# A change to a kernel

A Trainium2 kernel in raw Bass for eight cores. Each change is traced through the code before it is run; then its result is given, and at the end why.

## The inputs

From the reference program:

~~~python
kernel_name = 'mk_recurrent_d1_jaxref_r4_e6d03b'
_drawn_inputs = setup_inputs
def setup_inputs(seed: int=0):
    np.random.seed(seed)
    _w = jnp.asarray
    def _L0_attn_setup():
        import jax, jax.numpy as jnp
        import numpy as np
        B, S, D = (8, 512, 256)
        key = jax.random.key(seed)
        k1, k2, k3, k4 = jax.random.split(key, 4)
        x = jax.random.normal(k1, (B, S, D), dtype=jnp.float32)
        W0 = jax.random.normal(k2, (D, D), dtype=jnp.float32) / jnp.sqrt(jnp.float32(D))
        Wkv = jax.random.normal(k3, (2 * D, D), dtype=jnp.float32) / jnp.sqrt(jnp.float32(D))
        bkv = jax.random.normal(k4, (2 * D,), dtype=jnp.float32) * 0.01
        eta = jnp.float32(0.1)
        return {'x': x, 'W0': W0, 'Wkv': Wkv, 'bkv': bkv, 'eta': eta}
    _L0_attn_in = _L0_attn_setup()
    def _L0_ffn_setup():
        import jax, jax.numpy as jnp
        import numpy as np
        HIDDEN = 256
        NUM_EXPERTS = 16
        TOP_K = 6
        EPS = 1e-10
        key = jax.random.key(seed)
        k1, k2, k3, k4 = jax.random.split(key, 4)
        tokens = jax.random.normal(k1, (4, 512, HIDDEN), dtype=jnp.float32)
        bound = 1.0 / np.sqrt(HIDDEN)
        router_w = jax.random.uniform(k2, (NUM_EXPERTS, HIDDEN), jnp.float32, -bound, bound)
        router_b = jax.random.uniform(k3, (NUM_EXPERTS,), jnp.float32, -bound, bound)
        expert_w = jax.random.normal(k4, (NUM_EXPERTS, HIDDEN, HIDDEN), dtype=jnp.float32) / np.sqrt(HIDDEN)
        return {'tokens': tokens, 'router_w': router_w, 'router_b': router_b, 'expert_w': expert_w}
    _L0_ffn_in = _L0_ffn_setup()
    _d = {'L0_attn_x': _L0_attn_in['x'], 'L0_attn_W0': _L0_attn_in['W0'], 'L0_attn_Wkv': _L0_attn_in['Wkv'], 'L0_attn_bkv': _L0_attn_in['bkv'], 'L0_attn_eta': _L0_attn_in['eta'], 'L0_ffn_router_w': _L0_ffn_in['router_w'], 'L0_ffn_router_b': _L0_ffn_in['router_b'], 'L0_ffn_expert_w': _L0_ffn_in['expert_w']}
    _x0 = _d['L0_attn_x']
    _d['L0_attn_x'] = jax.random.normal(jax.random.fold_in(jax.random.key(seed), 1), (8, 1024, 256), dtype=_x0.dtype)
    del _x0
    return _d
def setup_inputs(seed=0):
    import zlib
    import numpy as np
    out = dict(_drawn_inputs(seed))
    spreads = {}
    factors = {'L0_attn_bkv': 200.0}
    for name, (base, spread) in spreads.items():
        noise = np.random.default_rng([zlib.crc32(name.encode()), seed]).standard_normal(out[name].shape)
        drawn = base * np.exp(spread * noise) if base else spread * noise
        out[name] = jnp.asarray(drawn.astype(out[name].dtype))
    for name, factor in factors.items():
        out[name] = (out[name] * factor).astype(out[name].dtype)
    return out
~~~

## The kernel

This version passes the check below. Parts that the changes do not touch are left out, as marked.

~~~python
import concourse.bass as bass
from concourse import mybir
from contextlib import ExitStack
FP32 = mybir.dt.float32
FP16 = mybir.dt.float16
INT32 = mybir.dt.int32
ALU = mybir.AluOpType
ACT = mybir.ActivationFunctionType
AX = mybir.AxisListType
P = 128
CORES = 8
BATCH, STEPS, D = 8, 1024, 256
COLS = D // CORES
CHUNKS = STEPS * BATCH // P
CHUNK_STEPS = P // BATCH
HALVES = D // P
EXPERTS, TOP_K = 16, 6
VR = COLS + EXPERTS
LN_EPS, EPS = 1e-5, 1e-10
X_SCALE = 256.0
W_TOP = 16384.0
EXPONENT = 0x7F800000
MAGIC = 0x5F3759DF
LOWEST = -3.4028234663852886e38
GROUP = 4
PAIRS = 48
GROUP_SPANS = [(n, n + GROUP) for n in range(0, PAIRS, GROUP)] + [(n, n + 2) for n in range(PAIRS, CHUNKS, 2)]
GROUPS = len(GROUP_SPANS)
GROUP_OF = [g for g, (a, b) in enumerate(GROUP_SPANS) for _ in range(a, b)]
GROUP_END = [b - 1 for _, b in GROUP_SPANS]
NORM_GROUPS = [(0, 2), (2, 8)] + [(n, n + 8) for n in range(8, CHUNKS, 8)]
NEWTON_STEPS = 3
EARLY_OPS = 3 * NEWTON_STEPS
EARLY_NORMS = 2
NORM_GROUP_OF = [n for n, (a, b) in enumerate(NORM_GROUPS) for _ in range(a, b)]
NORM, TURN, GRAM, SQUARE, PROD4 = 5, 4, 3, 2, 1
EXPERT_ITER = [j + (j < CHUNKS - 1) for j in range(CHUNKS)]
MARKED, CHOSEN, GATES = 1, 2, 3
GATE_ITER = [max(GROUP_END[GROUP_OF[j]] + GATES, j + (GROUP + GATES - 1 if j < PAIRS - GROUP else
                                                      GATES + 2 if j < PAIRS else GATES + 1))
             for j in range(CHUNKS)]
DIRECT = CHUNKS - 2
SUM_ITER = [GATE_ITER[j] + (j < DIRECT) for j in range(CHUNKS)]
SILU_ITER = [SUM_ITER[j] + 1 for j in GROUP_END]
BESIDE = [CHUNKS - 5, CHUNKS - 3]
LAST_ITER = CHUNKS - 1
STATS_ITER = [0 if j < 14 else 1 if j < 16 else j // GROUP * GROUP - 14 + j % GROUP // 2 for j in range(CHUNKS)]
X_RING = 8
Z_RING = 10
S_RING = 6
G_RING = 3
E_BANKS = 2
N2T = P - 16
FULL_M = 72
def program(nc, x_in, state_in, expert_in, bias_in, out):
    ctx = ExitStack()
    with ctx:
        def sb(name, shape, dt=FP32):
            return ctx.enter_context(nc.sbuf_tensor(name, shape, dt))
        def pb(name, shape):
            return ctx.enter_context(nc.psum_tensor(name, shape, FP32))
        def sem(name):
            return ctx.enter_context(nc.semaphore(name))
# ... lines 64 to 72 left out
        neg_g = sb("neg_g", [P, 1])
        ident = sb("ident", [P, P])
# ... lines 75 to 97 left out
        xs = sb("xs", [P, X_RING, D])
# ... lines 99 to 103 left out
        m4 = sb("m4", [P, 2, P])
        prod4 = sb("prod4", [P, 2, 64])
        prod8 = sb("prod8", [P, 2, 32])
        s0 = sb("s0", [P, S_RING, P])
        rvl = sb("rvl", [P, CHUNKS, COLS + VR + 2])
        err = sb("err", [P, CHUNKS, COLS])
        top = sb("top", [P, CHUNKS, 8])
        shift_l = sb("shift_l", [P, G_RING, GROUP, EXPERTS])
        ex = sb("ex", [P, G_RING, GROUP, EXPERTS])
        rest = sb("rest", [P, G_RING, GROUP, EXPERTS + 2])
        sel = sb("sel", [P, G_RING, GROUP, EXPERTS])
        sel_u = sb("sel_u", [P, G_RING, GROUP, EXPERTS])
        ex_sum = sb("ex_sum", [P, G_RING, GROUP])
# ... lines 117 to 133 left out
        sg = sb("sg", [P, G_RING, GROUP, COLS])
        result = z_sum
        t_bank = pb("t_bank", [P, HALVES, D])
        gram_bank = pb("gram_bank", [P, 512])
        power_bank = pb("power_bank", [P, 512])
        factor_bank = pb("factor_bank", [P, 512])
        eighth_bank = pb("eighth_bank", [P, 512])
        chain_bank = pb("chain_bank", [P, 512])
        e_bank = [pb(f"e_bank{n}", [P, EXPERTS, COLS]) for n in range(E_BANKS)]
        t_ps = t_bank[:, :, 0:P]
        gram_ps = gram_bank[:, 0:P]
        sq_w, p4_w, p4s_w = P - 16, P - 32, P - 16
        n2_ps, m2_ps = power_bank[0:sq_w, 0:sq_w], power_bank[:, P:P + sq_w]
        p4_ps = power_bank[:, 2 * P:2 * P + p4_w]
        p4s_ps, prod4_ps = factor_bank[:, 0:p4s_w], factor_bank[:, p4s_w:p4s_w + 96]
        eighth_ps, prod12_ps = eighth_bank[0:FULL_M, 0:64], eighth_bank[0:FULL_M, 32:64]
        prod8_ps = eighth_bank[0:64, 0:64]
        mem_ps, err_ps = chain_bank[:, 0:COLS + VR], chain_bank[:, P:P + COLS]
        grad_ps = chain_bank[:, 2 * P:2 * P + HALVES * COLS]
        norm_ps = e_bank[E_BANKS - 1][:, 0, 0:EXPERTS]
        x_parts = NORM_GROUPS
        x_loaded = [sem(f"x_loaded{n}") for n in range(len(x_parts))]
        w_loaded = sem("w_loaded")
        small_loaded = sem("small_loaded")
        stored = sem("stored")
# ... lines 159 to 162 left out
        masks_scaled = sem("masks_scaled")
# ... lines 164 to 186 left out
        m1_ready = sem("m1_ready")
# ... lines 188 to 196 left out
        prod4_kept = sem("prod4_kept")
        s4_ready = sem("s4_ready")
        prod8_done = sem("prod8_done")
        eighths_ready = sem("eighths_ready")
        prod12_done = sem("prod12_done")
        s0_ready = sem("s0_ready")
        mem_done = sem("mem_done")
        resid_ready = sem("resid_ready")
        err_done = sem("err_done")
        err_ready = sem("err_ready")
        grad_done = sem("grad_done")
        state_ready = sem("state_ready")
        experts_done = sem("experts_done")
        experts_ready = sem("experts_ready")
        gated = sem("gated")
        gated_beside = sem("gated_beside")
        paired = sem("paired")
# ... lines 214 to 229 left out
        state = state_vr[:, :, 0:COLS]
        resid, value = rvl[:, :, 0:COLS], rvl[:, :, COLS:2 * COLS]
        logit, marked_logit = rvl[:, :, 2 * COLS:COLS + VR], rvl[:, :, 2 * COLS:]
        ROUTE, GUESS, NEWTON = 9, 5, 4 * NEWTON_STEPS
        def of(g):
            return slice(*GROUP_SPANS[g])
        def size(g):
            return GROUP_SPANS[g][1] - GROUP_SPANS[g][0]
        def end(g):
            return GROUP_SPANS[g][1]
        def chunk(j):
            return 0 <= j < CHUNKS
        G56, G58, G60, G62 = range(GROUPS - 4, GROUPS)
        def gated_by_vector(j):
            return j + 1 - sum(n <= j for n in BESIDE)
        def experts_at(k):
            return [j for j in range(CHUNKS) if EXPERT_ITER[j] == k]
        def group_after(k, lag):
            return [g for g in range(GROUPS) if GROUP_END[g] + lag == k]
# ... lines 249 to 280 left out
            def scaled_weights(h):
                pool.wait_ge(scale_step, 7)
                wide = w_scale[:].unsqueeze(2).broadcast_to([P, EXPERTS, COLS])
                nc.gpsimd.tensor_tensor(w_sq[:, h], w_raw[:, h], wide, ALU.mult).then_inc(w_scaled, 1)
            def low_weights(h):
                pool.wait_ge(w_scaled, h + 1)
                pool.wait_ge(w_high, h + 1)
                nc.gpsimd.tensor_tensor(w_lo[:, h], w_sq[:, h], w_hi[:, h], ALU.subtract).then_inc(w_low, 1)
# ... lines 289 to 308 left out
            def low_part(j):
                pool.wait_ge(xt_ready, 2 * (j + 1))
                r = j % X_RING
                nc.gpsimd.tensor_tensor(xt_lo[:, r].rearrange("p h t -> p (h t)"), xt[:, r].rearrange("p h t -> p (h t)"),
                                        xt_hi[:, r].rearrange("p h t -> p (h t)"), ALU.subtract).then_inc(lo_ready, 1)
            def first_factor(j):
                pool.wait_ge(m1_ready, j + 1)
                if j >= S_RING:
                    pool.wait_ge(err_done, j - S_RING + 1)
                nc.gpsimd.affine_select(out=s0[:, j % S_RING, :], in_=m1[:, j % 2, 1, :], compare_op=ALU.not_equal,
                                        fill=1.0, base=0, pattern=[[-1, P]],
                                        channel_multiplier=1).then_inc(first_ready, 1)
            def gate_beside(j):
                pool.wait_ge(experts_ready, j + 1)
                pool.wait_ge(gate_ready, GROUP_OF[j] + 1)
                pool.wait_ge(paired, j - 2)
                nc.gpsimd.tensor_tensor(prod[:, j % 3], z_raw[:, j % Z_RING],
                                        gate[:, j, :].unsqueeze(2).broadcast_to([P, EXPERTS, COLS]),
                                        ALU.mult).then_inc(gated_beside, 1)
# ... lines 328 to 339 left out
            def shift_logits(g):
                pool.wait_ge(top_ready, end(g))
                if g >= G_RING:
                    pool.wait_ge(ex_ready, g - G_RING + 1)
                nc.gpsimd.tensor_tensor(shift_l[:, g % G_RING, 0:size(g)], logit[:, of(g), :],
                                        top[:, of(g), 0:1].broadcast_to([P, size(g), EXPERTS]),
                                        ALU.subtract).then_inc(shifted_l, 1)
            def unscaled_choice(g):
                pool.wait_ge(route[g % G_RING], ROUTE * (g // G_RING) + 1)
                if g >= G_RING:
                    pool.wait_ge(gate_ready, g - G_RING + 1)
                nc.gpsimd.tensor_tensor(sel_u[:, g % G_RING, 0:size(g)], sel[:, g % G_RING, 0:size(g)],
                                        unscale[:].unsqueeze(1).broadcast_to([P, size(g), EXPERTS]),
                                        ALU.mult).then_inc(sel_scaled, 1)
            def before_silu(g):
                pool.wait_ge(summed, end(g))
                pool.wait_ge(eps_ready, g + 1)
                if g >= G_RING:
                    pool.wait_ge(silu_ready, g - G_RING + 1)
                nc.gpsimd.tensor_tensor(z[:, g % G_RING, 0:size(g)], z_sum[:, of(g), :],
                                        eps_term[:, of(g)].unsqueeze(2).broadcast_to([P, size(g), COLS]),
                                        ALU.add).then_inc(z_ready, 1)
            def readout(g):
                pool.wait_ge(err_ready, end(g))
                if g >= G_RING:
                    pool.wait_ge(sg_ready, g - G_RING + 1)
                nc.gpsimd.tensor_tensor(y[:, g % G_RING, 0:size(g)], err[:, of(g), :], value[:, of(g), :],
                                        ALU.add).then_inc(y_ready, 1)
            def output(g):
                pool.wait_ge(sg_ready, g + 1)
                nc.gpsimd.tensor_tensor(result[:, of(g), :], sg[:, g % G_RING, 0:size(g)], x_all[:, of(g), 0:COLS],
                                        ALU.add).then_inc(out_ready, 1)
# ... lines 372 to 426 left out
        def _(act):
# ... lines 428 to 430 left out
            def weight_squares():
                act.wait_ge(w_loaded, 16)
                nc.scalar.activation(w_sq[:].rearrange("p h e c -> p (h e c)"),
                                     w_raw[:].rearrange("p h e c -> p (h e c)"), ACT.Square).then_inc(w_squared, 1)
            def normalize(j):
                act.wait_ge(shift_ready, NORM_GROUP_OF[j] + 1)
                if NORM_GROUP_OF[j] < EARLY_NORMS:
                    act.wait_ge(early_rstd, NORM_GROUP_OF[j] + 1)
                if j >= X_RING:
                    act.wait_ge(grad_done, j - X_RING + 1)
                nc.scalar.activation(xs[:, j % X_RING, :], x_all[:, j, :], ACT.Identity, bias=shift[:, j:j + 1],
                                     scale=rstd[:, j:j + 1]).then_inc(xn_ready, 1)
            def experts_out(j):
                act.wait_ge(experts_done, j + 1)
                if j >= Z_RING:
                    act.wait_ge(gated, j - Z_RING + 1)
                nc.scalar.activation(z_raw[:, j % Z_RING], e_bank[j % E_BANKS][:], ACT.Copy).then_inc(experts_ready, 1)
            def turned_out(j):
                act.wait_ge(turned, j + 1)
                r = j % X_RING
                if j >= X_RING:
                    act.wait_ge(experts_done, j - X_RING + 1)
                    act.wait_ge(mem_done, j - X_RING + 1)
                nc.scalar.activation(xt_hi[:, r], t_ps, ACT.Copy).then_inc(xt_ready, 1)
                nc.scalar.activation(xt[:, r], t_ps, ACT.Copy).then_inc(xt_ready, 1)
            def squares_out(j):
                act.wait_ge(sq_done, j + 1)
                if j >= 2:
                    act.wait_ge(p4_done, j - 1)
                nc.scalar.activation(m2[0:sq_w, j % 2, P:P + sq_w], n2_ps, ACT.Copy).then_inc(n2_ready, 1)
            def turned_squares_out(j):
                act.wait_ge(sq_turned, j + 1)
                nc.scalar.activation(m2[:, j % 2, 0:sq_w], m2_ps, ACT.Copy).then_inc(m2_ready, 1)
            def fourths_out(j):
                act.wait_ge(p4_done, j + 1)
                if j >= 2:
                    act.wait_ge(prod12_done, j - 1)
                nc.scalar.activation(m4[:, j % 2, 0:p4_w], p4_ps, ACT.Copy).then_inc(m4_ready, 1)
            def product4_out(j):
                act.wait_ge(prod4_done, j + 1)
                if j >= 2:
                    act.wait_ge(prod8_done, j - 1)
                nc.scalar.activation(prod4[0:96, j % 2, :], prod4_ps[0:96, 32:96], ACT.Copy).then_inc(prod4_kept, 1)
            def eighths_out(j):
                act.wait_ge(prod8_done, j + 1)
                if j >= 2:
                    act.wait_ge(prod12_done, j - 1)
                nc.scalar.activation(prod8[0:64, j % 2, :], prod8_ps[:, 32:64], ACT.Copy).then_inc(eighths_ready, 1)
            def error_out(j):
                act.wait_ge(err_done, j + 1)
                nc.scalar.activation(err[:, j, :], err_ps, ACT.Copy).then_inc(err_ready, 1)
            def exponent(g):
                act.wait_ge(shifted_l, g + 1)
                if g >= G_RING:
                    act.wait_ge(route[g % G_RING], ROUTE * (g // G_RING - 1) + 3)
                nc.scalar.activation(ex[:, g % G_RING, 0:size(g)], shift_l[:, g % G_RING, 0:size(g)], ACT.Exp).then_inc(ex_ready, 1)
            def tanh(g):
                if g < G62:
                    act.wait_ge(z_ready, g + 1)
                else:
                    act.wait_ge(last_z_ready, 1)
                if g >= G_RING:
                    act.wait_ge(silu_ready, g - G_RING + 1)
                nc.scalar.activation(th[:, g % G_RING, 0:size(g)], z[:, g % G_RING, 0:size(g)], ACT.Tanh, scale=0.5).then_inc(th_ready, 1)
            weight_squares()
            normalize(0)
            normalize(1)
            turned_out(0)
            turned_out(1)
            act.wait_ge(zeros_ready, 5)
            squares_out(0)
            turned_squares_out(0)
# ... lines 503 to 506 left out
            normalize(2)
            eighths_out(0)
            fourths_out(1)
            turned_out(2)
            normalize(3)
            product4_out(1)
            error_out(0)
            eighths_out(1)
            turned_out(3)
            squares_out(2)
            turned_squares_out(2)
            normalize(4)
            normalize(5)
            fourths_out(2)
            turned_out(4)
            for k in range(1, LAST_ITER):
                if chunk(k + TURN):
                    turned_out(k + TURN)
                if chunk(k + PROD4):
                    product4_out(k + PROD4)
                if chunk(k):
                    error_out(k)
                if chunk(k + SQUARE):
                    squares_out(k + SQUARE)
                if chunk(k + NORM):
                    normalize(k + NORM)
                if chunk(k + SQUARE):
                    turned_squares_out(k + SQUARE)
                if chunk(k + PROD4):
                    eighths_out(k + PROD4)
                for g in group_after(k, MARKED):
                    exponent(g)
                for j in experts_at(k):
                    experts_out(j)
                if chunk(k + SQUARE):
                    fourths_out(k + SQUARE)
                for g in range(GROUPS):
                    if SILU_ITER[g] == k:
                        tanh(g)
            error_out(CHUNKS - 1)
            exponent(G62)
# ... lines 548 to 553 left out
        def _(dve):
            steps = [0]
            def link(ins):
                steps[0] += 1
                ins.then_inc(setup_step, 1)
                dve.wait_ge(setup_step, steps[0])
            def scaled_masks():
                dve.wait_ge(small_loaded, 32)
                link(nc.vector.tensor_scalar(neg_g[:], bias_eta[:, VR:], -2.0 / (BATCH * D * X_SCALE * X_SCALE), None,
                                             ALU.mult))
                dve.wait_ge(masks_ready, 2)
                nc.vector.tensor_scalar(masks[:], masks[:], neg_g[:], None, ALU.mult).then_inc(masks_scaled, 1)
            def first_state():
                w0, w_value = state_raw[:, :, 0:COLS], state_raw[:, :, COLS:2 * COLS]
                nc.vector.tensor_scalar(state_vr[:, :, COLS:], state_raw[:, :, COLS:], 1.0 / X_SCALE, None,
                                        ALU.mult).then_inc(vr_ready, 1)
                link(nc.vector.tensor_tensor(w0, w0, w_value, ALU.subtract))
                nc.vector.tensor_scalar(state, w0, 1.0 / X_SCALE, None, ALU.mult).then_inc(state_ready, 1)
                nc.vector.tensor_scalar(signed_bias[:, 0:COLS], bias_eta[:, 0:COLS], -1.0, None,
                                        ALU.mult).then_inc(bias_ready, 1)
                nc.vector.tensor_copy(signed_bias[:, COLS:], bias_eta[:, 0:VR]).then_inc(bias_ready, 1)
# ... lines 575 to 589 left out
            def scaled_deviations(n):
                c = slice(*NORM_GROUPS[n])
                dve.wait_ge(early_newton, EARLY_OPS * (n + 1))
                nc.vector.tensor_scalar(rstd[:, c], unscaled_rstd[:, c], X_SCALE, None, ALU.mult).then_inc(early_rstd, 1)
                nc.vector.scalar_tensor_tensor(out=shift[:, c], in0=neg_mean[:, c], scalar=X_SCALE,
                                               in1=unscaled_rstd[:, c], op0=ALU.mult,
                                               op1=ALU.mult).then_inc(shift_ready, 1)
            def weight_norms():
                dve.wait_ge(w_squared, 1)
                nc.vector.tensor_reduce(sq_part[:], w_sq[:].rearrange("p h e c -> p e h c"), AX.XY,
                                        ALU.add).then_inc(sq_ready, 1)
# ... lines 601 to 621 left out
            def high_weights(h):
                dve.wait_ge(scale_step, 7)
                wide = w_scale[:].unsqueeze(2).broadcast_to([P, EXPERTS, COLS])
                nc.vector.tensor_tensor(w_hi[:, h], w_raw[:, h], wide, ALU.mult).then_inc(w_high, 1)
            def statistics(j):
                dve.wait_ge(x_loaded[[a <= j < b for a, b in x_parts].index(True)], 16)
                if j >= 8:
                    dve.wait_ge(mv_ready, j - 7)
                nc.vector.bn_stats(stats[:, j % 8, :], x_all[:, j, :]).then_inc(stats_ready, 1)
            def mean_and_variance(j):
                dve.wait_ge(stats_ready, j + 1)
                nc.vector.bn_aggr(mv[:, j, :], stats[:, j % 8, :]).then_inc(mv_ready, 1)
            def guesses(n):
                c, base = slice(*NORM_GROUPS[n]), GUESS * n
                dve.wait_ge(mv_ready, NORM_GROUPS[n][1])
                nc.vector.tensor_scalar(vare[:, c], mv[:, c, 1], LN_EPS, None, ALU.add).then_inc(guess_step, 1)
                nc.vector.tensor_scalar(neg_half_v[:, c], mv[:, c, 1], LN_EPS, -0.5, ALU.add,
                                        ALU.mult).then_inc(guess_step, 1)
                nc.vector.tensor_scalar(neg_mean[:, c], mv[:, c, 0], -1.0, None, ALU.mult).then_inc(guess_step, 1)
                dve.wait_ge(guess_step, base + 1)
                nc.vector.tensor_scalar(half_bits[:, c], vare[:, c].bitcast(INT32), 1, None,
                                        ALU.logical_shift_right).then_inc(guess_step, 1)
                dve.wait_ge(guess_step, base + 4)
                nc.vector.tensor_scalar(root[0][:, c].bitcast(INT32), half_bits[:, c], -1.0, float(MAGIC), ALU.mult,
                                        ALU.add).then_inc(guess_step, 1)
            def masked_gram(j):
                dve.wait_ge(gram_done, j + 1)
                if j == 0:
                    dve.wait_ge(masks_scaled, 1)
                if j >= 2:
                    dve.wait_ge(sq_done, j - 1)
                    dve.wait_ge(first_ready, j - 1)
                nc.vector.tensor_tensor(m1[:, j % 2], gram_ps.unsqueeze(1).broadcast_to([P, 2, P]), masks[:],
                                        ALU.mult).then_inc(m1_ready, 1)
            def top_logits(j):
                dve.wait_ge(resid_ready, j + 1)
                nc.vector.max(top[:, j, :], logit[:, j, :]).then_inc(top_ready, 1)
            def second_factor(j):
                dve.wait_ge(p4_done, j + 1)
                r = j % S_RING
                nc.vector.tensor_tensor(s0[0:112, r, 16:P], s0[0:112, r, 16:P], p4s_ps[0:112, :],
                                        ALU.add).then_inc(s2_ready, 1)
            def third_factor(j):
                dve.wait_ge(prod4_kept, j + 1)
                r = j % S_RING
                nc.vector.tensor_tensor(s0[0:96, r, 32:P], s0[0:96, r, 32:P], prod4_ps[0:96, :],
                                        ALU.add).then_inc(s4_ready, 1)
            def fourth_factor(j):
                dve.wait_ge(prod12_done, j + 1)
                r = j % S_RING
                nc.vector.tensor_tensor(s0[0:64, r, 64:P], s0[0:64, r, 64:P], prod8_ps,
                                        ALU.add).then_inc(s0_ready, 1)
            def residual(j):
                dve.wait_ge(mem_done, j + 1)
                if j == 0:
                    dve.wait_ge(bias_ready, 2)
                nc.vector.tensor_tensor(rvl[:, j, 0:COLS + VR], mem_ps, signed_bias[:], ALU.add).then_inc(resid_ready, 1)
            def update(j):
                dve.wait_ge(grad_done, j + 1)
                dve.wait_ge(state_ready, j + 1)
                nc.vector.scalar_tensor_tensor(out=state, in0=grad_ps.rearrange("p (h c) -> p h c", h=HALVES),
                                               scalar=neg_g[:], in1=state, op0=ALU.mult,
                                               op1=ALU.add).then_inc(state_ready, 1)
            def gate_experts(j):
                dve.wait_ge(experts_ready, j + 1)
                dve.wait_ge(gate_ready, GROUP_OF[j] + 1)
                if 3 <= j < DIRECT + 3:
                    dve.wait_ge(paired, j - 2)
                if j >= DIRECT + 3:
                    dve.wait_ge(summed, j - 2)
                nc.vector.tensor_tensor(prod[:, j % 3], z_raw[:, j % Z_RING],
                                        gate[:, j, :].unsqueeze(2).broadcast_to([P, EXPERTS, COLS]),
                                        ALU.mult).then_inc(gated, 1)
            def sum_experts(j):
                if j < DIRECT:
                    dve.wait_ge(paired, j + 1)
                    terms = pair[:, j % 3]
                else:
                    dve.wait_ge(gated, gated_by_vector(j))
                    terms = prod[:, j % 3]
                nc.vector.tensor_reduce(z_sum[:, j, :], terms.rearrange("p e c -> p c e"), AX.X,
                                        ALU.add).then_inc(summed, 1)
            def mark(g):
                dve.wait_ge(top_ready, end(g))
                nc.vector.memset(top[:, of(g), TOP_K:8], LOWEST).then_inc(marked, 1)
            def replace(j):
                g = GROUP_OF[j]
                dve.wait_ge(marked, g + 1)
                if g >= G_RING:
                    dve.wait_ge(route[g % G_RING], ROUTE * (g // G_RING - 1) + 1)
                nc.vector.match_replace(rest[:, g % G_RING, j - GROUP_SPANS[g][0], :], top[:, j, :], marked_logit[:, j, :],
                                        LOWEST).then_inc(replaced, 1)
            def choose(g):
                r, n = g % G_RING, size(g)
                dve.wait_ge(replaced, end(g))
                dve.wait_ge(ex_ready, g + 1)
                if g >= G_RING:
                    dve.wait_ge(sel_scaled, g - G_RING + 1)
                nc.vector.scalar_tensor_tensor(out=sel[:, r, 0:n], in0=rest[:, r, 0:n, 0:EXPERTS], scalar=LOWEST,
                                               in1=ex[:, r, 0:n], op0=ALU.is_equal, op1=ALU.mult).then_inc(route[g % G_RING], 1)
            def both_sums(g):
                r, n = g % G_RING, size(g)
                dve.wait_ge(route[g % G_RING], ROUTE * (g // G_RING) + 1)
                nc.vector.tensor_reduce(sel_sum[:, r, 0:n], sel[:, r, 0:n], AX.X, ALU.add).then_inc(route[g % G_RING], 1)
                nc.vector.tensor_reduce(ex_sum[:, r, 0:n], ex[:, r, 0:n], AX.X, ALU.add).then_inc(route[g % G_RING], 1)
            def denominator(g):
                r, n = g % G_RING, size(g)
                dve.wait_ge(route[g % G_RING], ROUTE * (g // G_RING) + 3)
                nc.vector.scalar_tensor_tensor(out=denom[:, r, 0:n], in0=ex_sum[:, r, 0:n], scalar=EPS,
                                               in1=sel_sum[:, r, 0:n], op0=ALU.mult, op1=ALU.add).then_inc(route[g % G_RING], 1)
            def one_over_denominator(g):
                r, n = g % G_RING, size(g)
                dve.wait_ge(route[g % G_RING], ROUTE * (g // G_RING) + 4)
                nc.vector.reciprocal(rdenom[:, r, 0:n], denom[:, r, 0:n]).then_inc(route[g % G_RING], 1)
            def weights_total(g):
                r, n = g % G_RING, size(g)
                dve.wait_ge(route[g % G_RING], ROUTE * (g // G_RING) + 5)
                nc.vector.tensor_tensor(total[:, r, 0:n], sel_sum[:, r, 0:n], rdenom[:, r, 0:n],
                                        ALU.mult).then_inc(route[g % G_RING], 1)
            def guarded_total(g):
                r, n = g % G_RING, size(g)
                dve.wait_ge(route[g % G_RING], ROUTE * (g // G_RING) + 6)
                nc.vector.tensor_scalar(acc[:, r, 0:n], total[:, r, 0:n], EPS, None, ALU.max).then_inc(route[g % G_RING], 1)
                nc.vector.tensor_scalar(eps_term[:, of(g)], total[:, r, 0:n], EPS, None,
                                        ALU.mult).then_inc(eps_ready, 1)
            def one_over_total(g):
                r, n = g % G_RING, size(g)
                dve.wait_ge(route[g % G_RING], ROUTE * (g // G_RING) + 7)
                nc.vector.reciprocal(racc[:, r, 0:n], acc[:, r, 0:n]).then_inc(route[g % G_RING], 1)
            def gate_factor(g):
                r, n = g % G_RING, size(g)
                dve.wait_ge(route[g % G_RING], ROUTE * (g // G_RING) + 8)
                nc.vector.tensor_tensor(factor[:, r, 0:n], rdenom[:, r, 0:n], racc[:, r, 0:n],
                                        ALU.mult).then_inc(route[g % G_RING], 1)
            def gates(g):
                r, n = g % G_RING, size(g)
                dve.wait_ge(route[g % G_RING], ROUTE * (g // G_RING) + 9)
                dve.wait_ge(sel_scaled, g + 1)
                nc.vector.tensor_tensor(gate[:, of(g), :], sel_u[:, r, 0:n],
                                        factor[:, r, 0:n].unsqueeze(2).broadcast_to([P, n, EXPERTS]),
                                        ALU.mult).then_inc(gate_ready, 1)
            def silu(g):
                r, n = g % G_RING, size(g)
                dve.wait_ge(th_ready, g + 1)
                if g >= G_RING:
                    dve.wait_ge(sg_ready, g - G_RING + 1)
                nc.vector.scalar_tensor_tensor(out=silu2[:, r, 0:n], in0=th[:, r, 0:n], scalar=1.0, in1=z[:, r, 0:n],
                                               op0=ALU.add, op1=ALU.mult).then_inc(silu_ready, 1)
            def sum_before_silu(g):
                dve.wait_ge(summed, end(g))
                dve.wait_ge(eps_ready, g + 1)
                dve.wait_ge(silu_ready, g - G_RING + 1)
                nc.vector.tensor_tensor(z[:, g % G_RING, 0:size(g)], z_sum[:, of(g), :],
                                        eps_term[:, of(g)].unsqueeze(2).broadcast_to([P, size(g), COLS]),
                                        ALU.add).then_inc(last_z_ready, 1)
            def product(g):
                r, n = g % G_RING, size(g)
                dve.wait_ge(silu_ready, g + 1)
                dve.wait_ge(y_ready, g + 1)
                if g >= G_RING:
                    dve.wait_ge(out_ready, g - G_RING + 1)
                nc.vector.scalar_tensor_tensor(out=sg[:, r, 0:n], in0=silu2[:, r, 0:n], scalar=0.5, in1=y[:, r, 0:n],
                                               op0=ALU.mult, op1=ALU.mult).then_inc(sg_ready, 1)
# ... lines 785 to 813 left out
            high_weights(0)
            fourth_factor(0)
            second_factor(1)
            residual(0)
            high_weights(1)
            third_factor(1)
            statistics(8)
            masked_gram(2)
            top_logits(0)
            for j in range(9, 12):
                statistics(j)
            for j in range(8, 12):
                mean_and_variance(j)
            update(0)
            for j in range(12, 14):
                statistics(j)
                mean_and_variance(j)
            for k in range(1, LAST_ITER):
                routed, finished = group_after(k, CHOSEN), [g for g in range(GROUPS) if SILU_ITER[g] + 1 == k]
                fresh = [j for j in range(CHUNKS) if STATS_ITER[j] == k]
                if chunk(k + SQUARE):
                    masked_gram(k + SQUARE)
                if chunk(k - 1 + SQUARE):
                    second_factor(k - 1 + SQUARE)
                if chunk(k - 1 + PROD4):
                    fourth_factor(k - 1 + PROD4)
                residual(k)
                for g in group_after(k, MARKED):
                    mark(g)
                for g in routed:
                    choose(g)
                for j in range(CHUNKS):
# ... lines 846 to 865 left out
                    weights_total(g)
                for j in fresh:
                    if j + 1 == NORM_GROUPS[NORM_GROUP_OF[j]][1]:
                        guesses(NORM_GROUP_OF[j])
                for g in routed:
                    guarded_total(g)
                if not routed:
                    update(k)
                for g in group_after(k, MARKED):
                    for j in range(*GROUP_SPANS[g]):
                        replace(j)
                for g in routed:
                    one_over_total(g)
                if routed:
                    update(k)
                for g in routed:
                    gate_factor(g)
                for j in range(CHUNKS):
                    if SUM_ITER[j] == k:
                        sum_experts(j)
                for g in routed:
                    gates(g)
            choose(G60)
            sum_experts(CHUNKS - 6)
            both_sums(G60)
            fourth_factor(CHUNKS - 1)
            denominator(G60)
            residual(CHUNKS - 1)
            one_over_denominator(G60)
            weights_total(G60)
            top_logits(CHUNKS - 1)
            guarded_total(G60)
# ... lines 898 to 930 left out
        def _(pe):
            def transposes(j):
                pe.wait_ge(xn_ready, j + 1)
                if j >= 1:
                    pe.wait_ge(xt_ready, 2 * j)
                for h in range(HALVES):
                    last = nc.tensor.transpose(t_bank[:, h, 0:P], xs[:, j % X_RING, h * P:(h + 1) * P], ident[:])
                last.then_inc(turned, 1)
            def keep_warm(n):
                for _ in range(n):
                    nc.tensor.matmul(e_bank[0][:, 0:4, :], ident[:], ident[:], start=True, stop=True)
            def norms():
                pe.wait_ge(zeros_ready, 5)
                pe.wait_ge(sq_ready, 1)
                nc.tensor.matmul(norm_ps, ones[:], sq_part[:], start=True, stop=True).then_inc(norm_done, 1)
            def gram(j):
                pe.wait_ge(xt_ready, 2 * (j + 1))
                pe.wait_ge(lo_ready, j + 1)
                if j >= 1:
                    pe.wait_ge(m1_ready, j)
                hi, lo = xt_hi[:, j % X_RING], xt_lo[:, j % X_RING]
                for h in range(HALVES):
                    nc.tensor.matmul(gram_ps, hi[:, h, :], hi[:, h, :], start=(h == 0), stop=False)
                    nc.tensor.matmul(gram_ps, hi[:, h, :], lo[:, h, :], start=False, stop=False)
                for h in range(HALVES):
                    last = nc.tensor.matmul(gram_ps, lo[:, h, :], hi[:, h, :], start=False, stop=(h == HALVES - 1))
                last.then_inc(gram_done, 1)
            def squares(j):
                pe.wait_ge(m1_ready, j + 1)
                if j >= 1:
                    pe.wait_ge(m4_ready, j)
                m, mt = m1[:, j % 2, 0, :], m1[:, j % 2, 1, :]
                nc.tensor.matmul(n2_ps, m[:, 0:sq_w], mt[:, 16:P], start=True, stop=True).then_inc(sq_done, 1)
            def turned_squares(j):
                pe.wait_ge(n2_ready, j + 1)
                nc.tensor.transpose(m2_ps, m2[0:sq_w, j % 2, N2T:N2T + P], ident[0:sq_w, 0:sq_w]).then_inc(sq_turned, 1)
            def fourths(j):
                pe.wait_ge(m2_ready, j + 1)
                pe.wait_ge(first_ready, j + 1)
                if j >= 1:
                    pe.wait_ge(s4_ready, j)
                sq, sqt = m2[:, j % 2, 0:P], m2[:, j % 2, N2T:N2T + P]
                nc.tensor.matmul(p4_ps, sqt, sq[:, 0:p4_w], start=True, stop=True)
                nc.tensor.matmul(p4s_ps[0:112, :], sq[:, 0:112], s0[:, j % S_RING, 16:P], start=True,
                                 stop=True).then_inc(p4_done, 1)
            def product4(j):
                pe.wait_ge(m4_ready, j + 1)
                pe.wait_ge(s2_ready, j + 1)
                nc.tensor.matmul(prod4_ps[0:96, :], m4[:, j % 2, 0:96], s0[:, j % S_RING, 32:P], start=True,
                                 stop=True).then_inc(prod4_done, 1)
            def product8(j):
                pe.wait_ge(prod4_kept, j + 1)
                if j >= 1:
                    pe.wait_ge(s0_ready, j)
                nc.tensor.matmul(eighth_ps, m4[0:96, j % 2, 0:FULL_M], prod4[0:96, j % 2, :], start=True,
                                 stop=True).then_inc(prod8_done, 1)
            def product12(j):
                pe.wait_ge(eighths_ready, j + 1)
                nc.tensor.matmul(prod12_ps, m4[0:96, j % 2, 0:FULL_M], prod8[0:96, j % 2, :], start=False, stop=True,
                                 skip_group_check=True).then_inc(prod12_done, 1)
            def memory(j):
                pe.wait_ge(state_ready, j + 1)
                if j == 0:
                    pe.wait_ge(vr_ready, 1)
                for h in range(HALVES):
                    last = nc.tensor.matmul(mem_ps, xt[:, j % X_RING, h, :], state_vr[:, h, :], start=(h == 0),
                                            stop=(h == HALVES - 1))
                last.then_inc(mem_done, 1)
            def errors(j):
                pe.wait_ge(s0_ready, j + 1)
                pe.wait_ge(resid_ready, j + 1)
                nc.tensor.matmul(err_ps, s0[:, j % S_RING, :], resid[:, j, :], start=True,
                                 stop=True).then_inc(err_done, 1)
            def gradient(j):
                pe.wait_ge(err_ready, j + 1)
                for h in range(HALVES):
                    last = nc.tensor.matmul(grad_ps[:, h * COLS:(h + 1) * COLS],
                                            xs[:, j % X_RING, h * P:(h + 1) * P], err[:, j, :], start=True, stop=True)
                last.then_inc(grad_done, 1)
            def experts(j, part):
                if part == 0 and j == 0:
                    pe.wait_ge(scale_step, 7)
                    pe.wait_ge(w_high, HALVES)
                    pe.wait_ge(w_low, HALVES)
                if part == 0 and j >= E_BANKS:
                    pe.wait_ge(experts_ready, j - E_BANKS + 1)
                hi, lo, bank = xt_hi[:, j % X_RING], xt_lo[:, j % X_RING], e_bank[j % E_BANKS]
                x, w = ((hi[:, 0, :], w_hi[:, 0]), (hi[:, 0, :], w_lo[:, 0]), (hi[:, 1, :], w_hi[:, 1]),
                        (hi[:, 1, :], w_lo[:, 1]), (lo[:, 0, :], w_hi[:, 0]), (lo[:, 1, :], w_hi[:, 1]))[part]
                ins = nc.tensor.matmul(bank[:], x, w, start=(part == 0), stop=(part == 5))
                if part == 5:
                    ins.then_inc(experts_done, 1)
            pe.wait_ge(ident_ready, 1)
            keep_warm(12)
            transposes(0)
            keep_warm(3)
            transposes(1)
            norms()
            gram(0)
# ... lines 1030 to 1040 left out
            product8(0)
            fourths(1)
            transposes(2)
            product12(0)
            memory(0)
            product4(1)
            keep_warm(1)
            errors(0)
            product8(1)
            gram(2)
            gradient(0)
            transposes(3)
            product12(1)
            squares(2)
            turned_squares(2)
            gram(3)
            fourths(2)
            transposes(4)
            for k in range(1, LAST_ITER):
                memory(k)
                experts(k - 1, 0)
                if chunk(k + TURN):
                    transposes(k + TURN)
# ... lines 1064 to 1069 left out
                experts(k - 1, 3)
                product8(k + PROD4)
                experts(k - 1, 4)
                if chunk(k + SQUARE):
                    turned_squares(k + SQUARE)
                experts(k - 1, 5)
                gradient(k)
                if chunk(k + GRAM):
                    gram(k + GRAM)
                if chunk(k + SQUARE):
                    fourths(k + SQUARE)
                product12(k + PROD4)
            memory(CHUNKS - 1)
            for part in range(3):
                experts(CHUNKS - 2, part)
            errors(CHUNKS - 1)
            for part in range(3, 6):
                experts(CHUNKS - 2, part)
            for part in range(6):
                experts(CHUNKS - 1, part)
def kernel(L0_attn_x, L0_attn_W0, L0_attn_Wkv, L0_attn_bkv, L0_attn_eta, L0_ffn_router_w, L0_ffn_router_b,
# ... lines 1091 to 1094 left out
    def turned(a, core, axis):
        a = np.asarray(a)
        head, tail = np.split(a, [core * COLS], axis=axis)
        return np.concatenate([tail, head], axis=axis)
    def halves(w):
        return np.ascontiguousarray(w.reshape(HALVES, P, -1).transpose(1, 0, 2))
# ... lines 1101 to 1105 left out
    for core in range(CORES):
# ... lines 1107 to 1117 left out
    args = [nc.dram_tensor(n, a.shape, mybir.dt.from_np(a.dtype), kind="ExternalInput").ap()
            for n, a in in_maps[0].items()]
    out = nc.dram_tensor("out_rows", (P, CHUNKS, COLS), FP32, kind="ExternalOutput").ap()
# ... lines 1121 to 1125 left out
~~~

## The check

Each version is built for the chip and then run in the instruction-level simulator with its race detector on. The run must end, and the outputs must be finite and agree with the reference within bounds. A version can fail by a data race, a semaphore race, a deadlock, NaN or inf, wrong values, a read of memory that it has not written, or a refusal by the build. The simulator fills memory that was never written with NaN and refuses most reads of bytes that still belong to an earlier tile. The race detector takes semaphore waits and drains, with what follows from them, as order. Queue order serves between TensorE's matmuls and transposes, except in the row-tile case below; on another engine it does not order a compute instruction's write after an earlier compute instruction's read, whatever the distance. It also counts as data races, when nothing orders them, two engines on one PSUM bank and 32-partition quadrant, reads included; two matmuls from different row tiles of one tiling mode into one bank and quadrant; and two Pool instructions in which different Q7 cores both read or both write the same 16 partitions, the cores being counted from each operand's start partition. A wait on an engine's compute instruction covers its earlier compute instructions. Most reads of SBUF or PSUM bytes last written under another tensor's name are refused, padding included.

## Change 1, to the kernel above

~~~diff
--- before.py
+++ after.py
@@ -107,6 +107,7 @@
         s0 = sb("s0", [P, S_RING, P])
         rvl = sb("rvl", [P, CHUNKS, COLS + VR + 2])
         err = sb("err", [P, CHUNKS, COLS])
+        err_scaled = sb("err_scaled", [P, 2, COLS])
         top = sb("top", [P, CHUNKS, 8])
         shift_l = sb("shift_l", [P, G_RING, GROUP, EXPERTS])
         ex = sb("ex", [P, G_RING, GROUP, EXPERTS])
@@ -137,7 +138,7 @@
         gram_bank = pb("gram_bank", [P, 512])
         power_bank = pb("power_bank", [P, 512])
         factor_bank = pb("factor_bank", [P, 512])
-        eighth_bank = pb("eighth_bank", [P, 512])
+        state_bank = pb("state_bank", [P, 512])
         chain_bank = pb("chain_bank", [P, 512])
         e_bank = [pb(f"e_bank{n}", [P, EXPERTS, COLS]) for n in range(E_BANKS)]
         t_ps = t_bank[:, :, 0:P]
@@ -146,10 +147,10 @@
         n2_ps, m2_ps = power_bank[0:sq_w, 0:sq_w], power_bank[:, P:P + sq_w]
         p4_ps = power_bank[:, 2 * P:2 * P + p4_w]
         p4s_ps, prod4_ps = factor_bank[:, 0:p4s_w], factor_bank[:, p4s_w:p4s_w + 96]
-        eighth_ps, prod12_ps = eighth_bank[0:FULL_M, 0:64], eighth_bank[0:FULL_M, 32:64]
-        prod8_ps = eighth_bank[0:64, 0:64]
+        eighth_ps, prod12_ps = gram_bank[0:FULL_M, P:P + 64], gram_bank[0:FULL_M, P + 32:P + 64]
+        prod8_ps = gram_bank[0:64, P:P + 64]
         mem_ps, err_ps = chain_bank[:, 0:COLS + VR], chain_bank[:, P:P + COLS]
-        grad_ps = chain_bank[:, 2 * P:2 * P + HALVES * COLS]
+        state_ps = state_bank[:, 0:HALVES * COLS]
         norm_ps = e_bank[E_BANKS - 1][:, 0, 0:EXPERTS]
         x_parts = NORM_GROUPS
         x_loaded = [sem(f"x_loaded{n}") for n in range(len(x_parts))]
@@ -204,6 +205,7 @@
         resid_ready = sem("resid_ready")
         err_done = sem("err_done")
         err_ready = sem("err_ready")
+        step_ready = sem("step_ready")
         grad_done = sem("grad_done")
         state_ready = sem("state_ready")
         experts_done = sem("experts_done")
@@ -479,6 +481,16 @@
             def error_out(j):
                 act.wait_ge(err_done, j + 1)
                 nc.scalar.activation(err[:, j, :], err_ps, ACT.Copy).then_inc(err_ready, 1)
+            def error_scaled(j):
+                act.wait_ge(err_done, j + 1)
+                if j == 0:
+                    act.wait_ge(masks_scaled, 1)
+                nc.scalar.activation(err_scaled[:, j % 2, :], err_ps, ACT.Copy, scale=neg_g[:]).then_inc(step_ready, 1)
+            def update(j):
+                act.wait_ge(grad_done, j + 1)
+                act.wait_ge(state_ready, j + 1)
+                nc.scalar.activation(state, state_ps.rearrange("p (h c) -> p h c", h=HALVES),
+                                     ACT.Copy).then_inc(state_ready, 1)
             def exponent(g):
                 act.wait_ge(shifted_l, g + 1)
                 if g >= G_RING:
@@ -510,8 +522,10 @@
             turned_out(2)
             normalize(3)
             product4_out(1)
+            error_scaled(0)
             error_out(0)
             eighths_out(1)
+            update(0)
             turned_out(3)
             squares_out(2)
             turned_squares_out(2)
@@ -520,24 +534,24 @@
             fourths_out(2)
             turned_out(4)
             for k in range(1, LAST_ITER):
+                if chunk(k + NORM):
+                    normalize(k + NORM)
                 if chunk(k + TURN):
                     turned_out(k + TURN)
                 if chunk(k + PROD4):
                     product4_out(k + PROD4)
-                if chunk(k):
-                    error_out(k)
+                error_scaled(k)
                 if chunk(k + SQUARE):
                     squares_out(k + SQUARE)
-                if chunk(k + NORM):
-                    normalize(k + NORM)
+                eighths_out(k + PROD4)
                 if chunk(k + SQUARE):
                     turned_squares_out(k + SQUARE)
-                if chunk(k + PROD4):
-                    eighths_out(k + PROD4)
+                error_out(k)
                 for g in group_after(k, MARKED):
                     exponent(g)
                 for j in experts_at(k):
                     experts_out(j)
+                update(k)
                 if chunk(k + SQUARE):
                     fourths_out(k + SQUARE)
                 for g in range(GROUPS):
@@ -676,12 +690,6 @@
                 if j == 0:
                     dve.wait_ge(bias_ready, 2)
                 nc.vector.tensor_tensor(rvl[:, j, 0:COLS + VR], mem_ps, signed_bias[:], ALU.add).then_inc(resid_ready, 1)
-            def update(j):
-                dve.wait_ge(grad_done, j + 1)
-                dve.wait_ge(state_ready, j + 1)
-                nc.vector.scalar_tensor_tensor(out=state, in0=grad_ps.rearrange("p (h c) -> p h c", h=HALVES),
-                                               scalar=neg_g[:], in1=state, op0=ALU.mult,
-                                               op1=ALU.add).then_inc(state_ready, 1)
             def gate_experts(j):
                 dve.wait_ge(experts_ready, j + 1)
                 dve.wait_ge(gate_ready, GROUP_OF[j] + 1)
@@ -817,14 +825,14 @@
             residual(0)
             high_weights(1)
             third_factor(1)
+            masked_gram(2)
             statistics(8)
-            masked_gram(2)
             top_logits(0)
             for j in range(9, 12):
                 statistics(j)
             for j in range(8, 12):
                 mean_and_variance(j)
-            update(0)
+            fourth_factor(1)
             for j in range(12, 14):
                 statistics(j)
                 mean_and_variance(j)
@@ -835,8 +843,6 @@
                     masked_gram(k + SQUARE)
                 if chunk(k - 1 + SQUARE):
                     second_factor(k - 1 + SQUARE)
-                if chunk(k - 1 + PROD4):
-                    fourth_factor(k - 1 + PROD4)
                 residual(k)
                 for g in group_after(k, MARKED):
                     mark(g)
@@ -869,15 +875,12 @@
                         guesses(NORM_GROUP_OF[j])
                 for g in routed:
                     guarded_total(g)
-                if not routed:
-                    update(k)
+                fourth_factor(k + PROD4)
                 for g in group_after(k, MARKED):
                     for j in range(*GROUP_SPANS[g]):
                         replace(j)
                 for g in routed:
                     one_over_total(g)
-                if routed:
-                    update(k)
                 for g in routed:
                     gate_factor(g)
                 for j in range(CHUNKS):
@@ -888,7 +891,6 @@
             choose(G60)
             sum_experts(CHUNKS - 6)
             both_sums(G60)
-            fourth_factor(CHUNKS - 1)
             denominator(G60)
             residual(CHUNKS - 1)
             one_over_denominator(G60)
@@ -948,6 +950,8 @@
                 pe.wait_ge(lo_ready, j + 1)
                 if j >= 1:
                     pe.wait_ge(m1_ready, j)
+                if j >= 2:
+                    pe.wait_ge(s0_ready, j - 1)
                 hi, lo = xt_hi[:, j % X_RING], xt_lo[:, j % X_RING]
                 for h in range(HALVES):
                     nc.tensor.matmul(gram_ps, hi[:, h, :], hi[:, h, :], start=(h == 0), stop=False)
@@ -980,8 +984,7 @@
                                  stop=True).then_inc(prod4_done, 1)
             def product8(j):
                 pe.wait_ge(prod4_kept, j + 1)
-                if j >= 1:
-                    pe.wait_ge(s0_ready, j)
+                pe.wait_ge(m1_ready, min(j + 2, CHUNKS))
                 nc.tensor.matmul(eighth_ps, m4[0:96, j % 2, 0:FULL_M], prod4[0:96, j % 2, :], start=True,
                                  stop=True).then_inc(prod8_done, 1)
             def product12(j):
@@ -999,13 +1002,16 @@
             def errors(j):
                 pe.wait_ge(s0_ready, j + 1)
                 pe.wait_ge(resid_ready, j + 1)
+                if j >= 1:
+                    pe.wait_ge(err_ready, j)
                 nc.tensor.matmul(err_ps, s0[:, j % S_RING, :], resid[:, j, :], start=True,
                                  stop=True).then_inc(err_done, 1)
             def gradient(j):
-                pe.wait_ge(err_ready, j + 1)
+                pe.wait_ge(step_ready, j + 1)
                 for h in range(HALVES):
-                    last = nc.tensor.matmul(grad_ps[:, h * COLS:(h + 1) * COLS],
-                                            xs[:, j % X_RING, h * P:(h + 1) * P], err[:, j, :], start=True, stop=True)
+                    last = nc.tensor.matmul(state_ps[:, h * COLS:(h + 1) * COLS],
+                                            xs[:, j % X_RING, h * P:(h + 1) * P], err_scaled[:, j % 2, :],
+                                            start=False, stop=True, skip_group_check=True)
                 last.then_inc(grad_done, 1)
             def experts(j, part):
                 if part == 0 and j == 0:
@@ -1020,6 +1026,10 @@
                 ins = nc.tensor.matmul(bank[:], x, w, start=(part == 0), stop=(part == 5))
                 if part == 5:
                     ins.then_inc(experts_done, 1)
+            def begin_state():
+                pe.wait_ge(state_ready, 1)
+                nc.tensor.matmul(state_ps.rearrange("p (h c) -> p h c", h=HALVES), ident[:], state, start=True,
+                                 stop=False, skip_group_check=True)
             pe.wait_ge(ident_ready, 1)
             keep_warm(12)
             transposes(0)
@@ -1044,17 +1054,17 @@
             product12(0)
             memory(0)
             product4(1)
-            keep_warm(1)
+            begin_state()
             errors(0)
+            gram(2)
             product8(1)
-            gram(2)
             gradient(0)
+            product12(1)
             transposes(3)
-            product12(1)
             squares(2)
             turned_squares(2)
+            fourths(2)
             gram(3)
-            fourths(2)
             transposes(4)
             for k in range(1, LAST_ITER):
                 memory(k)
@@ -1073,12 +1083,12 @@
                 if chunk(k + SQUARE):
                     turned_squares(k + SQUARE)
                 experts(k - 1, 5)
+                product12(k + PROD4)
                 gradient(k)
+                if chunk(k + SQUARE):
+                    fourths(k + SQUARE)
                 if chunk(k + GRAM):
                     gram(k + GRAM)
-                if chunk(k + SQUARE):
-                    fourths(k + SQUARE)
-                product12(k + PROD4)
             memory(CHUNKS - 1)
             for part in range(3):
                 experts(CHUNKS - 2, part)
~~~

### Trace

1. The hunks in order.
 - A new SBUF tile `err_scaled` [P, 2, 32].
 - `eighth_bank` is replaced by `state_bank`. `eighth_ps`/`prod12_ps`/`prod8_ps` move to columns 128 to 192 of `gram_bank`. `grad_ps` in `chain_bank` becomes `state_ps` in `state_bank`.
 - A new semaphore `step_ready`.
 - ACT gains `error_scaled` and `update`; its loop is reordered.
 - DVE loses `update`. `masked_gram(2)` moves ahead of `statistics(8)`. `fourth_factor(1)` joins the prologue, `fourth_factor(k + PROD4)` moves to the end of trip k, and the tail copy goes.
 - PE: `gram` gains an `s0_ready` wait; `product8` swaps `s0_ready` for `m1_ready`; `errors` gains `err_ready`; `gradient` waits on `step_ready` and accumulates. `begin_state` is new, and `product12`, `fourths` and `gram` are reordered.

2. Space and operands. `err_scaled` adds 256 bytes per partition. Eight PSUM banks remain: t, gram, power, factor, state, chain and two e banks. `error_scaled` reads PSUM and writes SBUF on ScalarE with a [P,1] scale, and ScalarE takes such a pointer scale. `neg_g` is written before `masks_scaled` rises, and `error_scaled(0)` waits for that.

3. Are partial states kept in `state_bank`? `begin_state` starts with `start=True`, setting the bits of 64 columns. `gradient` uses `start=False`, and nothing else writes this bank, so the bits stay set and each matmul adds. The Trainium skill's PSUM page gives this rule for `has_written`. Scaling err by `neg_g` before the product gives the old sum. Closed.

4. Does ACT read `state_ps` while PE writes it? `update(j)` waits `grad_done >= j + 1`. `gradient(j+1)` waits `step_ready >= j + 2`, whose increment comes from an ACT instruction behind `update(j)`. Closed. `update(j)` overwrites `state` after `memory(j)`, which precedes `gradient(j)` on PE, so `grad_done` covers it. `state_ready` gets its first increment from DVE, and ACT's begin only after waiting for it. At the end it holds 1 + 63 = 64, which `memory(63)` needs.

5. `err_scaled` ring of 2: `error_scaled(j)` waits for `errors(j)`, issued after `gradient(j-2)`. Closed. In `chain_bank`, `error_out(k)` can now trail `gradient`, but `memory(k+1)` waits `state_ready >= k + 2`, from `update(k)` behind `error_out(k)` on ACT. `errors(k)` waits `resid_ready`, so `residual(k)` is clear of it. Closed.

6. Does a `gram` clear the bits between `product8(j)` and `product12(j)`? Prologue: `gram(2)`, `product8(1)`, `gradient(0)`, `product12(1)`. Loop: `product8(k+1)`, experts part 4, `turned_squares`, experts part 5, `product12(k+1)`, with `gram(k+3)` last. None comes between, so `product12` still adds.

7. Bank conflicts in `gram_bank`, trip k=1: `gram(3)` in the prologue waits `s0_ready >= 2`, which is `fourth_factor(1)`. `masked_gram(3)` follows `gram_done`. `product8(2)` waits `m1_ready >= 4`, `eighths_out(2)` waits `prod8_done`, `product12(2)` waits `eighths_ready`, and `fourth_factor(2)` waits `prod12_done`. `gram(4)` then waits `s0_ready >= 3`. At the last trip, k=62, no `gram(65)` exists. `product8(63)` waits `m1_ready >= 64`, and it must also follow `fourth_factor(62)`. `errors(62)` waits `s0_ready >= 63`; it is absent from the loop's printed tail, so it sits in the omitted lines ahead of `product8`. Closed.

8. The DVE factor chain in `s0`. `third_factor(j)` reads and writes `s0[0:96, r, 32:P]`; `fourth_factor(j)` reads and writes `s0[0:64, r, 64:P]`. They overlap on partitions 0 to 63, columns 64 to 127. Both run on DVE, where queue order does not order a write after an earlier read. What orders them? `fourth_factor(j)` has one wait: `dve.wait_ge(prod12_done, j + 1)`.
 - Before: PE ran `fourths(k + SQUARE)` ahead of `product12(k + PROD4)`. `fourths(k+2)` has `pe.wait_ge(s4_ready, j)` with j = k+2, the increment of `third_factor(k+1)`. So `prod12_done >= k + 2` carried the completion of `third_factor(k+1)`.
 - After: `product12(k+1)` precedes `fourths(k+2)`. That edge is gone from this path.

9. Is there another edge into `product12(k+1)`? PE's earlier waits in trip k, those of `experts(0, 0)` in trip 1 aside, are for `state_ready`, `xn_ready`, `xt_ready`, `experts_ready`, `m1_ready`, `m4_ready`, `s2_ready`, `prod4_kept`, `resid_ready`, `s0_ready`, `n2_ready`, `err_ready` and `eighths_ready`. The DVE ones among them are `m1_ready` (k+3, `masked_gram(k+2)`), `s2_ready` (`second_factor(k+1)`), `resid_ready` (`residual(k)`) and `s0_ready` (k+1). All are issued before `third_factor(k+1)`: that call needs `second_factor(k+1)` of the same trip and is not among the printed calls up to `residual(k)`, so it lies in the omitted lines 846 to 865, after them. `prod4_kept` comes from ACT, whose `product4_out` waits only for `prod4_done`. The removed `s0_ready` wait in `product8(k+1)` covered only `fourth_factor(k)`.

10. Does DVE itself wait between the two on something issued after `third_factor`? Prologue: `third_factor(1)`, `masked_gram(2)`, statistics, `mean_and_variance`, `fourth_factor(1)`. The waits on `stats_ready` cover j=1, as does `m1_ready >= 3` in `product8(1)`. In trips 1, 2 and 3 there are fresh statistics (j=14 and 15 at k=1, 16 and 17 at k=2, 18 and 19 at k=3), whose `stats_ready` waits may cover it, depending on omitted order.
 Trip k=4: `STATS_ITER` gives 20 and 21 at k=6, so none are fresh. `group_after(4, CHOSEN)` needs `GROUP_END` 2, so nothing is routed. `GATE_ITER[0]` is max(6, 6) = 6, so no gating or summing. The first finished group has `SILU_ITER` 11, so trip 12. `mark(0)` precedes the omitted part and `replace` follows `fourth_factor`. What is left to DVE is `top_logits(4)`, which waits `resid_ready >= 5`, met by `residual(4)` ahead of `third_factor(5)`. Removing `update(k)` takes no cover away, as its waits concerned other producers. Trip 8 is alike.
 So `third_factor(5)` and `fourth_factor(5)` touch `s0[0:64, 5, 64:128]` with no wait between them that covers the first.

11. Does the old tail show the same need? Formerly `fourth_factor(63)` came after `choose(G60)` and `both_sums(G60)`, whose `route` wait covered `third_factor(63)` where no `fourths(64)` existed. That cover existed there and is missing at trip 4. The arithmetic would probably still be right in practice, but the detector takes waits and drains as order.

12. Weighing: the accumulation, the banks and the rings close, and no cycle appears in the traced waits. The fault is the lost `s4_ready` edge through `fourths`. It depends on no timing, since order is judged by waits. The exact position of `third_factor` is omitted, but every position left to it lies after `residual(k)` and before `fourth_factor(k+1)`. The forecast is a data race on `s0` between two DVE instructions, met about trip 4.

Verdict before the run: it fails with a data race (chance of passing: 12 in 100).

### Result

The version failed with a data race.

~~~text
RaceCondition: Single-core race (core 0)
READ(s0) without proper synchronization with prior op WRITE(s0) which is DVE instruction #128, but this READ is only synchronized with DVE instructions through #126.
Prior Instruction I-3630 : DVE TensorTensor wait:S[prod4_kept]>=6 out=[dt.float32@s0_set+672:[[768, 96], [1, 96]]] in=[dt.float32@s0_set+672:[[768, 96], [1, 96]], dt.float32@factor_bank_set+112:[[512, 96], [1, 96]]] op=AluOpType.add  update:S[s4_ready]++1
Current Instruction I-3634 : DVE TensorTensor wait:S[prod12_done]>=6 out=[dt.float32@s0_set+704:[[768, 64], [1, 64]]] in=[dt.float32@s0_set+704:[[768, 64], [1, 64]], dt.float32@gram_bank_set+128:[[512, 64], [1, 64]]] op=AluOpType.add  update:S[s0_ready]++1
~~~

## Trying a fix

Steps 8 and 10 found it: offsets 672 and 704 are ring slot 5, columns 32 and 64, so #128 is `third_factor(5)`. `fourth_factor(5)` waits only for `prod12_done` >= 6. It needs its own `s4_ready` wait; PE's new order can then stay.

~~~diff
--- before.py
+++ after.py
@@ -683,4 +683,5 @@
             def fourth_factor(j):
                 dve.wait_ge(prod12_done, j + 1)
+                dve.wait_ge(s4_ready, j + 1)
                 r = j % S_RING
                 nc.vector.tensor_tensor(s0[0:64, r, 64:P], s0[0:64, r, 64:P], prod8_ps,
~~~

The new wait covers `third_factor(j)`, which already stands earlier on DVE, so no cycle arises. One increment per chunk makes j + 1 the right count, the tail included. In each trip it also covers older DVE work, replacing the cover that the removed `update` had from its own `state_ready` wait. The remaining risk is a later race or a numerical difference that the stop at slot 5 hid, perhaps in left-out lines; the traced banks and rings close. Chance of passing: 85 in 100.

The patched version passed the check.

The run confirms that the wait closes the reported pair and that it completes with values within bounds (the patched version was not run on a chip). It cures the fault, because it waits for the `third_factor(j)` write itself. It gives up nothing of the change: `product12` stays ahead of `fourths`. The forecast's "already stands earlier on DVE" rests, for later chunks, on left-out lines.

## Why change 1 failed

The deciding rule is the message's: a VectorE read after an earlier VectorE write needs synchronization. Before the change, `fourth_factor(5)` ran in trip 5, behind `second_factor(6)` and its `p4_done` wait on `fourths(6)`, and `product12(5)` stood behind the same call. The change moves `fourth_factor(5)` to trip 4, ahead of `second_factor(6)`, and `product12(5)` ahead of `fourths(6)`, so both covers go.

The chip is unclear. The Trainium skill's VectorE page says the DRAIN does not make a same-engine read-after-write safe, with stale tails measured, but that one intervening DVE op removed them. What runs between the two here is largely in left-out lines.

The trace in hindsight. The forecast was right, and by the real cause. Step 8 decided it: "That edge is gone from this path." Step 10 picked k=4 and the pair at slot 5, which the message names.

False: step 10, "Removing `update(k)` takes no cover away, as its waits concerned other producers". Its wait for `state_ready >= k + 1` was, from k=1, on VectorE's own `update(k-1)` and covered the VectorE instructions before that. It did not reach `third_factor(k+1)`, so the verdict stands.

Also false: step 10, "Trip 8 is alike", after saying of trip 4 "no gating or summing". `GATE_ITER[2]` is max(6, 8) = 8, and `SUM_ITER[1]` is 7+1 = 8, so trip 8 gates and sums. Step 1 says that `fourth_factor(k + PROD4)` moves to the end of trip k; `replace`, `one_over_total`, `gate_factor`, `sum_experts` and `gates` still follow it. Step 9 says that `product4_out` waits only for `prod4_done`; for j >= 2 it also waits `prod8_done >= j - 1`, which is an earlier PE instruction and does not cover `third_factor(j)`. Nothing rested on these.

Step 8's write-after-read rule is not the pair reported, which is a read after a write. Step 11's "probably still be right in practice" was a guess and remains unsettled. Steps 7, 9 and 10 placed calls in left-out lines; the message confirms the missing order for j=5. The pass of the patched version supports steps 3 to 7 under the simulator.

To carry over. When a change reorders TensorE or VectorE work, list the waits that each moved instruction stood behind: two VectorE instructions on overlapping SBUF may have been ordered only through another call's wait, as here through `s4_ready` in `fourths`.
